# A change to a kernel

A Trainium2 kernel in raw Bass. Each change is traced through the code before it is run; then its result is given, and at the end why.

## The inputs

The reference program's inputs, by name, type and shape:

~~~text
x: float32 [64, 32, 512]
ctx_1024: float32 [64, 257, 512]
L0_xattn_ln_gamma: float32 [512]
L0_xattn_ln_beta: float32 [512]
L0_xattn_w_q: float32 [512, 1024]
L0_xattn_w_kv: float32 [512, 2048]
L0_xattn_w_out: float32 [1024, 512]
L0_xattn_b_out: float32 [512]
L0_xattn_gate: float32 [1]
L0_attn_W_Q: float32 [512, 512]
L0_attn_W_K: float32 [512, 512]
L0_attn_W_V: float32 [512, 512]
L0_ffn_w_gate: int32 [1536, 512]
L0_ffn_w_up: int32 [1536, 512]
L0_ffn_w_down: int32 [512, 1536]
~~~

## The kernel

This version passes the check below. Parts that the changes do not touch are left out, as marked.

~~~python
from contextlib import ExitStack
import concourse.bass as bass
from concourse import mybir
ALU = mybir.AluOpType
ACT = mybir.ActivationFunctionType
F32 = mybir.dt.float32
F32R = mybir.dt.float32r
AX_X = mybir.AxisListType.X
P = 128
EPS = 1e-5
class Count:
    def __init__(self, sem, per, credit=0):
        self.sem, self.per, self.credit = sem, per, credit
    def at(self, turn, n):
        first = turn if isinstance(turn, int) else turn.min_val
        assert first * self.per + self.credit + n > 0
        return turn * self.per + (self.credit + n)
class Chain:
    def __init__(self, eng, sem, turn, per):
        self.eng, self.sem, self.turn, self.per, self.n = eng, sem, turn, per, 0
    def step(self, ins):
        self.n += 1
        ins.then_inc(self.sem, 1)
        self.eng.wait_ge(self.sem, self.turn * self.per + self.n)
class Scope:
    def __init__(self, nc, ctx, name):
        self.nc, self.ctx, self.name = nc, ctx, name
    def sb(self, name, shape, dt=F32):
        return self.ctx.enter_context(self.nc.sbuf_tensor(f"{self.name}_{name}", shape, dt))
    def pair(self, name, shape):
        return self.sb(name + "_hi", shape, F32R), self.sb(name + "_lo", shape, F32R)
# ... lines 32 to 35 left out
    def count(self, name, per, credit=0):
        return Count(self.sem(name), per, credit)
def f32(ap):
    return ap.bitcast(F32)
def three(pe, out, lhs, rhs, start, stop):
    pe.matmul(out, lhs[0], rhs[0], start=start, stop=False)
    pe.matmul(out, lhs[0], rhs[1], start=False, stop=False)
    return pe.matmul(out, lhs[1], rhs[0], start=False, stop=stop)
def load_split(nc, name, pieces, width, dt=F32, scale=1.0):
    RING = 6
    with ExitStack() as ctx:
        s = Scope(nc, ctx, name)
        raw = [s.sb(f"raw{i}", [P, width], dt) for i in range(RING)]
# ... lines 49 to 52 left out
        def _(sp):
            for n, (src, hi, lo) in enumerate(pieces):
                if n >= RING:
                    sp.wait_ge(lo_done, n - RING + 1)
                sp.dma_start(raw[n % RING][:, :], src).then_inc(loaded[n % RING], 16)
        @block.scalar
        def _(act):
            for n, (src, hi, lo) in enumerate(pieces):
                act.wait_ge(loaded[n % RING], 16 * (n // RING + 1))
                act.activation(hi, raw[n % RING][:, :], ACT.Copy, scale=scale).then_inc(hi_done, 1)
        @block.vector
        def _(dve):
            for n, (src, hi, lo) in enumerate(pieces):
                dve.wait_ge(loaded[n % RING], 16 * (n // RING + 1))
                dve.wait_ge(hi_done, n + 1)
                dve.scalar_tensor_tensor(lo, raw[n % RING][:, :], scale, f32(hi), ALU.mult,
                                         ALU.subtract).then_inc(lo_done, 1)
def norm_moments(dve, chain, src, stats, moments, shifted, tiles, asked):
    for i in range(tiles):
        ins = dve.bn_stats(stats[:, i, :], src[:, i, :])
    chain.step(ins)
    dve.memset(shifted[:, 0:tiles], EPS)
    for i in range(tiles):
        ins = dve.bn_aggr(moments[:, i, :], stats[:, i, :])
    chain.step(ins)
    dve.tensor_tensor(shifted[:, 0:tiles], shifted[:, 0:tiles], moments[:, 0:tiles, 1], ALU.add)\
        .then_inc(asked.sem, 1)
def norm_scale(dve, dst, src, moments, rstd, tiles):
    for i in range(tiles):
# ... lines 82 to 88 stand in the diff
    N = TT * P
    TURNS = tokens // N
    with ExitStack() as ctx:
        s = Scope(nc, ctx, "q")
        w = s.pair("wq", [P, DC * inner])
        wsrc = wq.rearrange("(c p) n -> c p n", p=P)
        pieces = []
        for c in range(DC):
            for h in range(inner // dim):
                a = c * inner + h * dim
                pieces.append((wsrc[c, :, h * dim:(h + 1) * dim], w[0][:, a:a + dim], w[1][:, a:a + dim]))
        load_split(nc, "qw", pieces, dim)
        wt = [t[:, :].rearrange("p (c n) -> p c n", c=DC) for t in w]
        xin, xn, xn2 = s.sb("xin", [P, TT, dim]), s.sb("xn", [P, TT, dim]), s.sb("xn2", [P, TT, dim])
        stats, moments = s.sb("stats", [P, TT, 6]), s.sb("moments", [P, TT, 2])
        shifted, rstd, power = s.sb("shifted", [P, TT]), s.sb("rstd", [P, TT]), s.sb("power", [P, TT])
        ident = s.sb("ident", [P, P])
        g, b = s.sb("gamma", [P, DC]), s.sb("beta", [P, DC])
        affine = s.sb("affine", [P, DC, N])
        xT = s.pair("xT", [P, DC, N])
        q = s.pair("q", [P, PAIRS, N])
        ps = s.psum()
# ... lines 111 to 115 left out
        turned, affine_done = s.count("turned", DC), s.count("affine_done", DC, 0)
        xhi_done, xlo_done = s.count("xhi_done", DC), s.count("xlo_done", DC)
        q_ready, qhi_done, qlo_done = s.count("q_ready", PAIRS), s.count("qhi_done", PAIRS), s.count("qlo_done", PAIRS)
        block = ctx.enter_context(nc.Block())
        @block.sync
        def _(sp):
            sp.dma_start(ident[:, :], identity).then_inc(once, 16)
            sp.dma_start(g[:, :], gamma).then_inc(once, 16)
            sp.dma_start(b[:, :], beta).then_inc(once, 16)
            with sp.Fori(0, TURNS) as t:
                sp.wait_ge(normed.sem, normed.at(t, 0))
                sp.dma_start(xin[:, :, :], x[bass.ds(t * N, N), :].rearrange("(i p) d -> p i d", p=P))\
# ... lines 128 to 137 left out
        def _(dve):
            dve.sem_inc(normed.sem, 1)
            dve.wait_ge(once, 48)
            with dve.Fori(0, TURNS) as t:
# ... lines 142 to 149 left out
                for c in range(DC):
                    dve.wait_ge(turned.sem, turned.at(t, c + 1))
                    dve.tensor_scalar(affine[:, c, :], ps[:, c, :], g[:, c:c + 1], b[:, c:c + 1],
                                      ALU.mult, ALU.add).then_inc(affine_done.sem, 1)
                for c in range(DC):
                    dve.wait_ge(xhi_done.sem, xhi_done.at(t, c + 1))
                    dve.tensor_tensor(xT[1][:, c, :], affine[:, c, :], f32(xT[0][:, c, :]), ALU.subtract)\
                        .then_inc(xlo_done.sem, 1)
                for j in range(PAIRS):
                    dve.wait_ge(qhi_done.sem, qhi_done.at(t, j + 1))
                    dve.scalar_tensor_tensor(q[1][:, j, :], ps[:, 4 + j % 4, :], scale, f32(q[0][:, j, :]),
                                             ALU.mult, ALU.subtract).then_inc(qlo_done.sem, 1)
        @block.scalar
        def _(act):
            act.sem_inc(q_stored.sem, 32)
            with act.Fori(0, TURNS) as t:
                for c in range(DC):
                    act.wait_ge(affine_done.sem, affine_done.at(t, c + 1))
                    act.activation(xT[0][:, c, :], affine[:, c, :], ACT.Copy).then_inc(xhi_done.sem, 1)
                for j in range(PAIRS):
                    act.wait_ge(q_ready.sem, q_ready.at(t, j + 1))
                    if j == 0:
                        act.wait_ge(q_stored.sem, q_stored.at(t, 0))
                    act.activation(q[0][:, j, :], ps[:, 4 + j % 4, :], ACT.Copy, scale=scale)\
# ... lines 174 to 181 stand in the diff
        def _(pe):
            pe.wait_ge(once, 48)
            with pe.Fori(0, TURNS) as t:
                pe.wait_ge(normed.sem, normed.at(t, 1))
                for c in range(DC):
                    for i in range(TT):
                        mm = pe.transpose(ps[:, c, i * P:(i + 1) * P], xn2[:, i, c * P:(c + 1) * P], ident[:, :])
                    mm.then_inc(turned.sem, 1)
                pe.wait_ge(xlo_done.sem, xlo_done.at(t, DC))
                for j in range(PAIRS):
                    if j >= 4:
                        pe.wait_ge(qlo_done.sem, qlo_done.at(t, j - 3))
                    for c in range(DC):
# ... lines 195 to 205 stand in the diff
    KT = SK // P
    SKE = SK + 1
    HT = P // SQ
    TILES = heads // HT
    HE = inner // heads
    assert SK == KT * P + 1 and TILES == 4 and DC == 4 and KT == 2
    with ExitStack() as ctx:
        s = Scope(nc, ctx, "x")
        wk = s.pair("wk", [P, PAIRS * dim])
        w_v = s.pair("wv", [P, DC * inner])
        wk_src, wv_src = wkT.rearrange("(j p) d -> j p d", p=P), wv.rearrange("(c p) n -> c p n", p=P)
        pieces = [(wk_src[j], wk[0][:, j * dim:(j + 1) * dim], wk[1][:, j * dim:(j + 1) * dim]) for j in range(PAIRS)]
        for c in range(DC):
            for h in range(inner // dim):
                a = c * inner + h * dim
                pieces.append((wv_src[c, :, h * dim:(h + 1) * dim], w_v[0][:, a:a + dim], w_v[1][:, a:a + dim]))
        load_split(nc, "xw", pieces, dim)
        wk = [a[:, :].rearrange("p (j d) -> p j d", j=PAIRS) for a in wk]
# ... lines 224 to 230 stand in the diff
        prob = s.sb("prob", [P, TILES, SKE])
        pT = s.pair("pT", [P, KT, heads * SQ])
# ... lines 233 to 255 stand in the diff
        mixed = s.count("mixed", GB * DC, 2 * DC)
# ... lines 257 to 263 stand in the diff
        @block.sync
        def _(sp):
            sp.dma_start(ident[:, :], identity).then_inc(once, 16)
            sp.wait_ge(cleared, 1)
            with sp.Fori(0, TURNS) as t:
                def load_context(b):
                    sp.wait_ge(Tlo_done.sem, Tlo_done.at(t, b))
                    sp.dma_start(raw_T[:, :, :], ctx_T[t * GB + b].rearrange("(c p) k -> p c k", p=P))\
                        .then_inc(T_loaded.sem, 16)
# ... lines 273 to 286 stand in the diff
                for row, src in ((0, v_hi), (32, v_lo), (64, v_hi)):
                    sp.dma_start(f32(last_v[row:row + GB, :]), src[bass.ds(t * GB, GB), :]).then_inc(v_loaded.sem, 16)
                for b in range(2, GB):
# ... lines 290 to 304 stand in the diff
                    pool.tensor_tensor(cT[b % 2][1][:, :, 0:SK], raw_T[:, :, :], f32(cT[b % 2][0][:, :, 0:SK]),
                                       ALU.subtract).then_inc(Tlo_done.sem, 1)
# ... lines 307 to 345 stand in the diff
                    for i in range(TILES):
# ... lines 347 to 393 stand in the diff
        @block.vector
# ... lines 395 to 419 stand in the diff
                        dve.tensor_tensor(pT[1][:, k, :], ps[:, T_BANK[k], :], f32(pT[0][:, k, :]), ALU.subtract)\
                            .then_inc(pT_lo.sem, 1)
                    dve.wait_ge(last_hi.sem, last_hi.at(t, b + 1))
                    dve.wait_ge(last_copy.sem, last_copy.at(t, b + 1))
                    dve.tensor_tensor(last_p[64:64 + GB, :, b, :],
                                      ps[0:GB, L_BANK, :].rearrange("p (h q) -> p h q", q=SQ),
                                      f32(last_p[0:GB, :, b, :]), ALU.subtract).then_inc(last_lo.sem, 1)
                def split_mixed(b):
                    for c in range(DC):
                        dve.wait_ge(mixed_hi.sem, mixed_hi.at(t, b * DC + c + 1))
# ... lines 430 to 450 stand in the diff
                    act.wait_ge(scores_ready.sem, scores_ready.at(t, (b - 1) * TILES))
                    act.activation(cT[b % 2][0][:, :, 0:SK], raw_T[:, :, :], ACT.Copy).then_inc(Thi_done.sem, 1)
                def split_n(b):
# ... lines 454 to 502 stand in the diff
    with ExitStack() as ctx:
        s = Scope(nc, ctx, "v")
        lT = s.pair("lT", [P, DC, B])
        raw = s.sb("raw", [P, DC, B])
        v = s.pair("v", [B, inner])
        ps = s.psum()
        loaded, hi_done, lo_done, ready = s.sem("loaded"), s.sem("hi_done"), s.sem("lo_done"), s.sem("ready")
        vhi_done, vlo_done, stored = s.sem("vhi_done"), s.sem("vlo_done"), s.sem("stored")
        block = ctx.enter_context(nc.Block())
        acc = ps[0:B, 0:2, :]
        @block.sync
        def _(sp):
            sp.dma_start(raw[:, :, :], last_T.rearrange("(c p) b -> p c b", p=P)).then_inc(loaded, 16)
            sp.wait_ge(vhi_done, 1)
            sp.dma_start(v_hi, f32(v[0][:, :])).then_inc(stored, 16)
            sp.wait_ge(vlo_done, 1)
            sp.dma_start(v_lo, f32(v[1][:, :])).then_inc(stored, 16)
            sp.wait_ge(stored, 32)
        @block.scalar
        def _(act):
            act.wait_ge(loaded, 16)
            act.activation(lT[0][:, :, :], raw[:, :, :], ACT.Copy).then_inc(hi_done, 1)
            act.wait_ge(ready, 2)
            act.activation(v[0][:, :].rearrange("p (h n) -> p h n", h=2), acc, ACT.Copy).then_inc(vhi_done, 1)
        @block.vector
        def _(dve):
            dve.wait_ge(hi_done, 1)
            dve.tensor_tensor(lT[1][:, :, :], raw[:, :, :], f32(lT[0][:, :, :]), ALU.subtract).then_inc(lo_done, 1)
            dve.wait_ge(vhi_done, 1)
            dve.tensor_tensor(v[1][:, :].rearrange("p (h n) -> p h n", h=2), acc,
                              f32(v[0][:, :]).rearrange("p (h n) -> p h n", h=2), ALU.subtract).then_inc(vlo_done, 1)
        @block.tensor
        def _(pe):
            pe.wait_ge(lo_done, 1)
            for h in range(2):
                for c in range(DC):
                    mm = three(pe, ps[0:B, h, :], [a[:, c, :] for a in lT],
                               [a[:, c, h * 512:(h + 1) * 512] for a in w_v], c == 0, c == DC - 1)
                mm.then_inc(ready, 1)
def head_attention(nc, x, out_w, bias, gate, wqkv, o_hi, o_lo, qkv, mixed_dram, x2, identity, block_mask):
    tokens, dim = x.shape
    PAIRS, DC, TT = out_w.shape[0] // P, dim // P, 4
    TURNS = tokens // (TT * P)
    H, HD = 16, dim // 16
    GT = P // H
    GROUPS = P // GT
    with ExitStack() as ctx:
# ... lines 550 to 553 left out
        for src, dst in [(out_w, wo)] + list(zip(wqkv, w3)):
# ... lines 555 to 572 left out
        bias_b, gate_b, tanh_b = s.sb("bias", [P, dim]), s.sb("gate", [P, 1]), s.sb("tanh", [P, 1])
# ... lines 574 to 576 left out
        ps = s.psum()
        Y, V, XT, OUT, Q, K, W = 0, 0, 1, 1, 2, 3, 4
# ... lines 579 to 602 left out
        def _(pool):
            pool.memset(power[:, :], -0.5).then_inc(power_set, 1)
            pool.wait_ge(power_set, 1)
            with pool.Fori(0, TURNS) as t:
                for i in range(TT):
# ... lines 608 to 613 left out
                    pool.dma_start(xin[i % 2][:, :], x[bass.ds(n, P), :]).then_inc(in_loaded[i % 2].sem, 16)
# ... lines 615 to 620 left out
        def _(sp):
            for dst, src in ((ident[:, :], identity), (mask[:, :], block_mask),
                             (bias_b[:, :], bias.partition_broadcast(P)), (gate_b[:, :], gate.partition_broadcast(P))):
                sp.dma_start(dst, src).then_inc(once, 16)
            with sp.Fori(0, TURNS) as t:
# ... lines 626 to 628 left out
                for i in range(TT + 2):
# ... lines 630 to 633 left out
                    if i < TT:
                        for k, (src, done) in enumerate(((vs, v_done), (ks, k_done), (qs, q_done))):
                            sp.wait_ge(done.sem, done.at(t, i + 1))
# ... lines 637 to 649 left out
            sp.wait_ge(x2_stored.sem, 16 + TURNS * x2_stored.per)
        @block.tensor
        def _(pe):
            pe.sem_inc(y_ready.sem, 2)
            pe.sem_inc(out_ready.sem, 1)
            pe.wait_ge(once, 64)
            with pe.Fori(0, TURNS) as t:
                for i in range(TT + 1):
                    if i < TT:
                        pe.wait_ge(in_loaded[i % 2].sem, in_loaded[i % 2].at(t, 48 * (i // 2 + 1)))
                        pe.wait_ge(v_done.sem, v_done.at(t, i))
                        for j in range(PAIRS):
                            mm = three(pe, ps[:, Y, :], [a[:, j, :] for a in oT[i % 2]], [a[:, j, :] for a in wo],
                                       j == 0, j == PAIRS - 1)
                        mm.then_inc(y_ready.sem, 1)
                    if i > 0:
                        pe.wait_ge(rows_read.sem, rows_read.at(t, 48 * i))
                        for k, bank, done in ((0, K, k_turned), (1, Q, q_turned)):
                            for u in range(4):
                                mm = pe.transpose(ps[:, bank, u * P:(u + 1) * P],
# ... lines 670 to 672 left out
                    if i < TT:
                        pe.wait_ge(normed.sem, normed.at(t, i + 1))
                        pe.wait_ge(out_done.sem, out_done.at(t, max(i - 1, 0)))
                        for c in range(DC):
                            mm = pe.transpose(ps[:, XT, c * P:(c + 1) * P], xn[:, 0, c * P:(c + 1) * P], ident[:, :])
                        mm.then_inc(x_turned.sem, 1)
                    if i > 0:
                        pe.wait_ge(qT_done.sem, qT_done.at(t, i))
                        pe.wait_ge(kT_done.sem, kT_done.at(t, i))
                        for r in range(4):
                            g = slice(r * HD, (r + 1) * HD)
                            for u in range(4):
                                mm = pe.matmul(ps[:, W + r, u * P:(u + 1) * P], kT[g, u, :], qT[g, u, :],
                                               start=True, stop=True)
                            mm.then_inc(dots_ready.sem, 1)
                    if i < TT:
                        pe.wait_ge(xlo_done.sem, xlo_done.at(t, i + 1))
                        for k, bank, done in ((1, K, k_ready), (0, Q, q_ready), (2, V, v_ready)):
                            if k == 2:
                                pe.wait_ge(y_free.sem, y_free.at(t, i + 1))
                            for c in range(DC):
                                mm = three(pe, ps[:, bank, :], [a[:, c * P:(c + 1) * P] for a in xT],
                                           [a[:, c, :] for a in w3[k]], c == 0, c == DC - 1)
                            mm.then_inc(done.sem, 1)
                    if i > 0:
                        pe.wait_ge(masked.sem, masked.at(t, 4 * i))
                        for g in range(GROUPS):
                            u, r = divmod(g, 4)
                            mm = pe.matmul(ps[:, OUT, g * HD:(g + 1) * HD], weights[:, r, u * P:(u + 1) * P],
# ... lines 702 to 733 left out
        def _(dve):
# ... lines 735 to 739 left out
            with dve.Fori(0, TURNS) as t:
                chain = Chain(dve, chain_sem, t, DVE_STEPS)
                for i in range(TT + 2):
                    if i < TT:
# ... lines 744 to 752 left out
                        src = here[:, :].rearrange("p (i d) -> p i d", i=1)
# ... lines 754 to 771 left out
                    if i < TT:
# ... lines 773 to 782 left out
                        dve.tensor_tensor(qs[:, :].rearrange("p (h e) -> p h e", h=H),
                                          ps[:, Q, :].rearrange("p (h e) -> p h e", h=H),
                                          qmax[:, :].rearrange("p (h e) -> p h e", e=1).to_broadcast([P, H, HD]),
                                          ALU.subtract).then_inc(q_shift.sem, 1)
# ... lines 787 to 792 left out
                        dve.tensor_tensor(ks[:, :].rearrange("p (h e) -> p h e", h=H),
                                          ks[:, :].rearrange("p (h e) -> p h e", h=H),
                                          inv[:, H:].rearrange("p (h e) -> p h e", h=1).to_broadcast([P, H, HD]),
                                          ALU.mult).then_inc(k_done.sem, 1)
                        dve.tensor_tensor(qs[:, :].rearrange("p (h e) -> p h e", h=H),
                                          qs[:, :].rearrange("p (h e) -> p h e", h=H),
                                          inv[:, 0:H].rearrange("p (h e) -> p h e", e=1).to_broadcast([P, H, HD]),
                                          ALU.mult).then_inc(q_done.sem, 1)
# ... lines 801 to 805 left out
def gated_mlp(nc, x2, wg, wu, wd, out, identity, scale):
    tokens, dim = x2.shape
    hidden = wg.shape[1]
    DC, HC, TT = dim // P, hidden // P, 4
    N = TT * P
    TURNS = tokens // N
    with ExitStack() as ctx:
# ... lines 813 to 816 left out
        for src, dst in ((wg, w_g), (wu, w_u), (wd, w_d)):
# ... lines 818 to 833 left out
        ps = s.psum()
# ... lines 835 to 839 left out
        turned, xhi_done, xlo_done = s.count("turned", DC), s.count("xhi_done", DC), s.count("xlo_done", DC)
# ... lines 841 to 847 left out
        def _(sp):
            sp.dma_start(ident[:, :], identity).then_inc(once, 16)
# ... lines 850 to 856 left out
            sp.wait_ge(stored.sem, 16 + 16 * TURNS)
# ... lines 858 to 865 left out
        def _(dve):
            dve.sem_inc(y_done.sem, 1)
# ... lines 868 to 891 left out
        def _(act):
            act.sem_inc(stored.sem, 16)
            with act.Fori(0, TURNS) as t:
                for c in range(DC):
                    act.wait_ge(turned.sem, turned.at(t, c + 1))
                    act.activation(xT[0][:, c, :], ps[:, c, :], ACT.Copy).then_inc(xhi_done.sem, 1)
                for k in range(HC):
# ... lines 899 to 905 left out
                    act.activation(h[k % 2][0][:, :], h32[:, :], ACT.Copy).then_inc(hhi_done.sem, 1)
        @block.tensor
        def _(pe):
            pe.wait_ge(once, 16)
            with pe.Fori(0, TURNS) as t:
                pe.wait_ge(normed.sem, normed.at(t, 1))
                pe.wait_ge(y_done.sem, y_done.at(t, 0))
                for c in range(DC):
                    for i in range(TT):
                        mm = pe.transpose(ps[:, c, i * P:(i + 1) * P], xn[:, i, c * P:(c + 1) * P], ident[:, :])
                    mm.then_inc(turned.sem, 1)
                pe.wait_ge(xlo_done.sem, xlo_done.at(t, DC))
                for k in range(HC + 1):
                    if k < HC:
                        if k >= 2:
                            pe.wait_ge(h_done.sem, h_done.at(t, k - 1))
                        for w, bank, done in ((w_g, 4, gate_ready), (w_u, 5, up_ready)):
                            for c in range(DC):
                                mm = three(pe, ps[:, bank + 2 * (k % 2), :], [a[:, c, k * P:(k + 1) * P] for a in w],
                                           [a[:, c, :] for a in xT], c == 0, c == DC - 1)
                            mm.then_inc(done.sem, 1)
                    if k > 0:
                        pe.wait_ge(hlo_done.sem, hlo_done.at(t, k))
                        for i in range(TT):
                            mm = three(pe, ps[:, i, :], [a[:, i * P:(i + 1) * P] for a in h[(k - 1) % 2]],
                                       [a[:, k - 1, :] for a in w_d], k == 1, k == HC)
                        mm.then_inc(down_done.sem if k < HC else y_ready.sem, 1)
def build(nc, x, ctx_nat, ctx_T, last_T, gamma, beta, wq, wkT, wv, w_out, b_out, gate, aq, ak, av, wg, wu, wd,
          identity, block_mask, out):
    tokens, dim = x.shape
    inner = wq.shape[1]
# ... lines 937 to 948 stand in the diff
    import numpy as np
    import concourse.bacc as bacc
    from concourse.bass_utils import run_bass_kernel_spmd
    a = {k: np.asarray(v) for k, v in inputs.items()}
    B, SQ, dim = a["x"].shape
    inner = a["L0_xattn_w_q"].shape[1]
    ctx = a["ctx_1024"]
    w_kv = a["L0_xattn_w_kv"]
    heads = 16
    laid = {
        "x": a["x"].reshape(B * SQ, dim),
        "ctx_nat": ctx,
        "ctx_T": ctx.transpose(0, 2, 1),
        "last_T": ctx[:, -1, :].T,
        "gamma": a["L0_xattn_ln_gamma"].reshape(-1, P).T,
        "beta": a["L0_xattn_ln_beta"].reshape(-1, P).T,
        "wq": a["L0_xattn_w_q"],
        "wkT": w_kv[:, :inner].T,
        "wv": w_kv[:, inner:],
# ... lines 968 to 976 left out
        "identity": np.eye(P, dtype=np.float32),
        "block_mask": np.kron(np.eye(P // heads, dtype=np.float32), np.ones((heads, heads), np.float32)),
# ... lines 979 to 981 left out
    aps = {k: nc.dram_tensor(k, v.shape, mybir.dt.from_np(v.dtype), kind="ExternalInput").ap() for k, v in laid.items()}
    out = nc.dram_tensor("out", [B * SQ, dim], F32, kind="ExternalOutput").ap()
    build(nc, out=out, **aps)
    r = run_bass_kernel_spmd(nc, [laid], core_ids=[0])
    return r.results[0]["out"].reshape(B, SQ, dim)
~~~

## The check

Each version is built for the chip and then run in the instruction-level simulator with its race detector on. The run must end, and the outputs must be finite and agree with the reference within bounds. A version can fail by a data race, a semaphore race, a deadlock, NaN or inf, wrong values, a read of memory that it has not written, or a refusal by the build. The simulator fills memory that was never written with NaN and refuses most reads of bytes that still belong to an earlier tile.

## Change 1, to the kernel above

~~~diff
--- before.py
+++ after.py
@@ -82,7 +82,7 @@
         ins = dve.tensor_scalar(dst[:, i, :], src[:, i, :], moments[:, i, 0:1], rstd[:, i:i + 1],
                                 ALU.subtract, ALU.mult)
     return ins
-def project_queries(nc, x, gamma, beta, wq, q_hi, q_lo, identity, scale):
+def project_queries(nc, x, gamma, beta, wq, q_dram, identity, scale):
     tokens, dim = x.shape
     inner = wq.shape[1]
     DC, PAIRS, TT = dim // P, inner // P, 4
@@ -174,8 +174,8 @@
                         .then_inc(qhi_done.sem, 1)
                 act.wait_ge(qhi_done.sem, qhi_done.at(t, PAIRS))
                 act.wait_ge(qlo_done.sem, qlo_done.at(t, PAIRS))
-                for dst, src in ((q_hi, q[0]), (q_lo, q[1])):
-                    act.dma_start(dst[:, :, bass.ds(t * N, N)].rearrange("j p n -> p j n"), f32(src[:, :, :]))\
+                for part in range(2):
+                    act.dma_start(q_dram[:, :, part, bass.ds(t * N, N)], f32(q[part][:, :, :]))\
                         .then_inc(q_stored.sem, 16)
             act.wait_ge(q_stored.sem, 32 * TURNS + 32)
         @block.tensor
@@ -195,11 +195,11 @@
                         mm = three(pe, ps[:, 4 + j % 4, :], [a[:, c, j * P:(j + 1) * P] for a in wt],
                                    [a[:, c, :] for a in xT], c == 0, c == DC - 1)
                     mm.then_inc(q_ready.sem, 1)
-def cross_attention(nc, ctx_nat, ctx_T, last_T, wkT, wv, q_hi, q_lo, v_hi, v_lo, o_hi, o_lo, identity, heads):
+def cross_attention(nc, ctx_nat, ctx_T, last_T, wkT, wv, q_dram, v_hi, v_lo, o_hi, o_lo, identity, heads):
     B, SK, dim = ctx_nat.shape
     inner = wv.shape[1]
     DC, PAIRS = dim // P, inner // P
-    tokens = q_hi.shape[2]
+    tokens = q_dram.shape[3]
     SQ = tokens // B
     GB = P // SQ
     TURNS = B // GB
@@ -224,7 +224,7 @@
         w_v = [a[:, :].rearrange("p (c n) -> p c n", c=DC) for a in w_v]
         last_values(nc, last_T, w_v, v_hi, v_lo)
         fold = s.pair("fold", [P, DC, GB, heads * SQ])
-        qz = [s.pair(f"qz{i}", [P, 2, P]) for i in range(2)]
+        qz = [s.sb(f"qz{i}", [P, 2, 2, 2, P], F32R) for i in range(2)]
         raw_n, raw_T = s.sb("raw_n", [P, KT, dim]), s.sb("raw_T", [P, DC, SK])
         cn = [s.pair(f"cn{i}", [P, KT, dim]) for i in range(2)]
         cT = [s.pair(f"cT{i}", [P, DC, SKE]) for i in range(2)]
@@ -233,23 +233,23 @@
         last_p = s.sb("last_p", [P, heads, GB, SQ], F32R)
         last_v = s.sb("last_v", [P, inner], F32R)
         last_z = s.sb("last_z", [P, GB, TILES, GB])
-        o = s.pair("o", [P, PAIRS, P])
+        o = [s.pair(f"o{i}", [P, 2, P]) for i in range(2)]
         ident = s.sb("ident", [P, P])
         negmax, total, share = s.sb("negmax", [P, TILES]), s.sb("total", [P, TILES]), s.sb("share", [P, TILES])
         ps = s.psum()
         S_BANK, T_BANK, L_BANK, M_BANK = (0, 1, 2, 5), (3, 4), 5, (6, 7)
         FOLD_BANK, O_BANK = (3, 4, 6, 7), (0, 1, 2, 5)
         once, cleared, act_cleared = s.sem("once"), s.sem("cleared"), s.sem("act_cleared")
-        qz_loaded = [s.count(f"qz_loaded{i}", 64 * PAIRS // 2) for i in range(2)]
+        qz_loaded = [s.count(f"qz_loaded{i}", 32 * PAIRS // 4) for i in range(2)]
         v_loaded = s.count("v_loaded", 48)
         n_loaded, T_loaded = s.count("n_loaded", 16 * GB), s.count("T_loaded", 16 * GB)
         nhi_done, Thi_done = s.count("nhi_done", GB), s.count("Thi_done", GB)
         nlo_done, Tlo_done = s.count("nlo_done", GB, 1), s.count("Tlo_done", GB, 1)
-        fold_ready = s.count("fold_ready", 2 * PAIRS, 4)
+        fold_ready = s.count("fold_ready", 2 * PAIRS, 8)
         fold_hi, fold_lo = s.count("fold_hi", 2 * PAIRS), s.count("fold_lo", 2 * PAIRS)
         scores_ready = s.count("scores_ready", GB * TILES, 2 * TILES)
         max_done, exp_done = s.count("max_done", GB * TILES), s.count("exp_done", GB * TILES)
-        share_done, probs_ready = s.count("share_done", GB), s.count("probs_ready", GB)
+        share_done, probs_ready = s.count("share_done", GB * TILES), s.count("probs_ready", GB * TILES)
         turned, last_turned = s.count("turned", GB * KT), s.count("last_turned", GB)
         pT_hi, pT_lo = s.count("pT_hi", GB * KT), s.count("pT_lo", GB * KT)
         last_hi, last_copy, last_lo = s.count("last_hi", GB), s.count("last_copy", GB), s.count("last_lo", GB)
@@ -257,7 +257,8 @@
         mixed_hi, mixed_lo = s.count("mixed_hi", GB * DC), s.count("mixed_lo", GB * DC)
         o_ready = s.count("o_ready", PAIRS, 1)
         o_hi_done, o_lo_done = s.count("o_hi_done", 2 * PAIRS), s.count("o_lo_done", 2 * PAIRS, 1)
-        o_stored, o_free = s.count("o_stored", 32), s.count("o_free", 1, 1)
+        o_stored = s.count("o_stored", 32 * PAIRS // 2, 64)
+        SCORES_AFTER = {3: (0,), 5: (1,), 7: (2, 3)}
         block = ctx.enter_context(nc.Block())
         def pair_of_heads(a, j, u):
             return a[:, 2 * u:2 * u + 2, :, 2 * j * SQ:2 * (j + 1) * SQ].rearrange("p c b n -> p (c b) n")
@@ -273,14 +274,14 @@
                     sp.wait_ge(nlo_done.sem, nlo_done.at(t, b))
                     sp.dma_start(raw_n[:, :, :], ctx_nat[t * GB + b, 0:KT * P, :].rearrange("(k p) d -> p k d", p=P))\
                         .then_inc(n_loaded.sem, 16)
-                for j in range(PAIRS):
-                    sp.wait_ge(fold_ready.sem, fold_ready.at(t, 2 * (j - 1)))
-                    for dst, src in zip(qz[j % 2], (q_hi, q_lo)):
-                        for h in range(2):
-                            sp.dma_start(f32(dst[h * HE:(h + 1) * HE, h, :]),
-                                         src[j, h * HE:(h + 1) * HE, bass.ds(t * P, P)])\
-                                .then_inc(qz_loaded[j % 2].sem, 16)
-                    if j == 1:
+                for j in range(0, PAIRS, 2):
+                    q = qz[j // 2 % 2]
+                    sp.wait_ge(fold_ready.sem, fold_ready.at(t, 2 * (j - 2)))
+                    for h in range(2):
+                        r = slice(h * HE, (h + 1) * HE)
+                        sp.dma_start(f32(q[r, :, :, h, :]), q_dram[r, j:j + 2, :, bass.ds(t * P, P)])\
+                            .then_inc(qz_loaded[j // 2 % 2].sem, 16)
+                    if j == 2:
                         load_context(0)
                 load_context(1)
                 sp.wait_ge(o_ready.sem, o_ready.at(t, 0))
@@ -290,15 +291,13 @@
                     load_context(b)
         @block.gpsimd
         def _(pool):
-            for ap in [last_z[:, :, :, :]]:
-                pool.memset(ap, 0.0)
-            for ap in [last_p[:, :, :, :], last_v[:, :]] + [a[:, :, :] for q in qz for a in q] +\
+            pool.memset(last_z[:, :, :, :], 0.0)
+            for ap in [last_p[:, :, :, :], last_v[:, :]] + [q[:, :, :, :, :] for q in qz] +\
                       [a[:, :, SK:SKE] for c in cT for a in c]:
                 last = pool.memset(f32(ap), 0.0)
             last.then_inc(cleared, 1)
             pool.sem_inc(nlo_done.sem, 1)
             pool.sem_inc(Tlo_done.sem, 1)
-            pool.sem_inc(o_free.sem, 1)
             with pool.Fori(0, TURNS) as t:
                 for b in range(GB):
                     pool.wait_ge(Thi_done.sem, Thi_done.at(t, b + 1))
@@ -307,39 +306,48 @@
                     pool.wait_ge(nhi_done.sem, nhi_done.at(t, b + 1))
                     pool.tensor_tensor(cn[b % 2][1][:, :, :], raw_n[:, :, :], f32(cn[b % 2][0][:, :, :]),
                                        ALU.subtract).then_inc(nlo_done.sem, 1)
-                pool.wait_ge(o_hi_done.sem, o_hi_done.at(t, 2 * PAIRS))
-                pool.wait_ge(o_lo_done.sem, o_lo_done.at(t, 2 * PAIRS))
-                for dst, src in zip((o_hi, o_lo), o):
-                    pool.dma_start(dst[:, :, bass.ds(t * P, P)].rearrange("j p n -> p j n"), f32(src[:, :, :]))\
-                        .then_inc(o_stored.sem, 16)
-                pool.wait_ge(o_stored.sem, o_stored.at(t, 32))
-                pool.sem_inc(o_free.sem, 1)
         @block.tensor
         def _(pe):
-            pe.sem_inc(fold_ready.sem, 4)
+            pe.sem_inc(fold_ready.sem, 8)
             pe.sem_inc(o_ready.sem, 1)
             pe.sem_inc(scores_ready.sem, 2 * TILES)
             pe.sem_inc(mixed.sem, 2 * DC)
             pe.wait_ge(once, 16)
             pe.wait_ge(cleared, 1)
             with pe.Fori(0, TURNS) as t:
+                def fold_pair(j):
+                    q = qz[j // 2 % 2]
+                    if j % 2 == 0:
+                        pe.wait_ge(qz_loaded[j // 2 % 2].sem, qz_loaded[j // 2 % 2].at(t, 32 * (j // 4 + 1)))
+                    for u in range(2):
+                        n = 2 * j + u
+                        if n >= 4:
+                            pe.wait_ge(fold_lo.sem, fold_lo.at(t, n - 3))
+                        for c in (2 * u, 2 * u + 1):
+                            mm = three(pe, ps[:, FOLD_BANK[n % 4], (c % 2) * 256:(c % 2) * 256 + 256],
+                                       [a[:, j, c * P:(c + 1) * P] for a in wk],
+                                       [q[:, j % 2, part].rearrange("p h (b q) -> p b h q", b=GB) for part in range(2)],
+                                       True, True)
+                        mm.then_inc(fold_ready.sem, 1)
+                def score_tile(b, i):
+                    for c in range(DC):
+                        mm = three(pe, ps[:, S_BANK[i], 0:SKE],
+                                   [a[:, c, b, i * P:(i + 1) * P] for a in fold],
+                                   [a[:, c, :] for a in cT[b % 2]], c == 0, c == DC - 1)
+                    mm.then_inc(scores_ready.sem, 1)
                 def scores(b):
                     pe.wait_ge(Tlo_done.sem, Tlo_done.at(t, b + 1))
                     for i in range(TILES):
-                        if b > 0:
-                            pe.wait_ge(exp_done.sem, exp_done.at(t, (b - 1) * TILES + i + 1))
-                            if S_BANK[i] == L_BANK:
-                                pe.wait_ge(last_copy.sem, last_copy.at(t, b))
-                                pe.wait_ge(last_lo.sem, last_lo.at(t, b))
-                        for c in range(DC):
-                            mm = three(pe, ps[:, S_BANK[i], 0:SKE],
-                                       [a[:, c, b, i * P:(i + 1) * P] for a in fold],
-                                       [a[:, c, :] for a in cT[b % 2]], c == 0, c == DC - 1)
-                        mm.then_inc(scores_ready.sem, 1)
+                        pe.wait_ge(exp_done.sem, exp_done.at(t, (b - 1) * TILES + i + 1))
+                        if S_BANK[i] == L_BANK:
+                            pe.wait_ge(last_copy.sem, last_copy.at(t, b))
+                            pe.wait_ge(last_lo.sem, last_lo.at(t, b))
+                        score_tile(b, i)
                 def turn_probs(b):
-                    pe.wait_ge(probs_ready.sem, probs_ready.at(t, b + 1))
                     for k in range(KT):
                         for i in range(TILES):
+                            if k == 0:
+                                pe.wait_ge(probs_ready.sem, probs_ready.at(t, b * TILES + i + 1))
                             mm = pe.transpose(ps[:, T_BANK[k], i * P:(i + 1) * P], prob[:, i, k * P:(k + 1) * P],
                                               ident[:, :])
                         mm.then_inc(turned.sem, 1)
@@ -347,47 +355,44 @@
                         mm = pe.transpose(ps[0:GB, L_BANK, i * P:(i + 1) * P], last_z[:, b, i, :], ident[:, :])
                     mm.then_inc(last_turned.sem, 1)
                 def mix(b):
-                    pe.wait_ge(pT_lo.sem, pT_lo.at(t, (b + 1) * KT))
                     pe.wait_ge(nlo_done.sem, nlo_done.at(t, b + 1))
                     for c in range(DC):
                         if b > 0 or c >= 2:
                             pe.wait_ge(mixed_lo.sem, mixed_lo.at(t, b * DC + c - 1))
                         for k in range(KT):
+                            if c == 0:
+                                pe.wait_ge(pT_lo.sem, pT_lo.at(t, b * KT + k + 1))
                             mm = three(pe, ps[:, M_BANK[c % 2], :],
                                        [a[:, k, c * P:(c + 1) * P] for a in cn[b % 2]],
                                        [a[:, k, :] for a in pT], k == 0, k == KT - 1)
                         mm.then_inc(mixed.sem, 1)
                 for j in range(PAIRS):
-                    pe.wait_ge(qz_loaded[j % 2].sem, qz_loaded[j % 2].at(t, 64 * (j // 2 + 1)))
-                    for u in range(2):
-                        n = 2 * j + u
-                        if n >= 4:
-                            pe.wait_ge(fold_lo.sem, fold_lo.at(t, n - 3))
-                        for c in (2 * u, 2 * u + 1):
-                            mm = three(pe, ps[:, FOLD_BANK[n % 4], (c % 2) * 256:(c % 2) * 256 + 256],
-                                       [a[:, j, c * P:(c + 1) * P] for a in wk],
-                                       [a[:, :, :].rearrange("p h (b q) -> p b h q", b=GB) for a in qz[j % 2]], True, True)
-                        mm.then_inc(fold_ready.sem, 1)
-                pe.wait_ge(fold_lo.sem, fold_lo.at(t, 2 * PAIRS))
-                pe.wait_ge(o_lo_done.sem, o_lo_done.at(t, 0))
-                for b in range(GB + 1):
-                    if b > 0:
-                        turn_probs(b - 1)
+                    fold_pair(j)
+                    for i in SCORES_AFTER.get(j, ()):
+                        pe.wait_ge(fold_lo.sem, fold_lo.at(t, 4 * (i + 1)))
+                        if i == 0:
+                            pe.wait_ge(Tlo_done.sem, Tlo_done.at(t, 1))
+                            pe.wait_ge(o_lo_done.sem, o_lo_done.at(t, 0))
+                        score_tile(0, i)
+                for b in range(1, GB + 1):
+                    turn_probs(b - 1)
                     if b < GB:
                         scores(b)
-                    if b > 0:
-                        mix(b - 1)
-                pe.wait_ge(v_loaded.sem, v_loaded.at(t, 48))
-                pe.wait_ge(last_copy.sem, last_copy.at(t, GB))
-                pe.wait_ge(last_lo.sem, last_lo.at(t, GB))
-                pe.wait_ge(mixed_lo.sem, mixed_lo.at(t, GB * DC))
+                    mix(b - 1)
                 for j in range(PAIRS):
                     if j >= 4:
                         pe.wait_ge(o_lo_done.sem, o_lo_done.at(t, 2 * (j - 3)))
                     out = ps[:, O_BANK[j % 4], 0:2 * P]
                     for c in range(DC):
+                        if j == 0:
+                            pe.wait_ge(mixed_lo.sem, mixed_lo.at(t, (GB - 1) * DC + c + 1))
                         three(pe, out, [a[:, c, j * P:(j + 1) * P] for a in w_v],
-                              [a[:, c, :, 2 * j * SQ:2 * (j + 1) * SQ].rearrange("p b (h q) -> p h b q", h=2) for a in fold], c == 0, False)
+                              [a[:, c, :, 2 * j * SQ:2 * (j + 1) * SQ].rearrange("p b (h q) -> p h b q", h=2)
+                               for a in fold], c == 0, False)
+                    if j == 0:
+                        pe.wait_ge(v_loaded.sem, v_loaded.at(t, 48))
+                        pe.wait_ge(last_copy.sem, last_copy.at(t, GB))
+                        pe.wait_ge(last_lo.sem, last_lo.at(t, GB))
                     pe.matmul(out, last_v[:, j * P:(j + 1) * P],
                               last_p[:, 2 * j:2 * j + 2, :, :].rearrange("p h b q -> p h (b q)"),
                               start=False, stop=True).then_inc(o_ready.sem, 1)
@@ -395,25 +400,18 @@
         def _(dve):
             dve.sem_inc(o_lo_done.sem, 1)
             with dve.Fori(0, TURNS) as t:
-                for n in range(2 * PAIRS):
-                    j, u = divmod(n, 2)
-                    dve.wait_ge(fold_hi.sem, fold_hi.at(t, n + 1))
-                    hi, lo = (pair_of_heads(a, j, u) for a in fold)
-                    dve.tensor_tensor(lo, ps[:, FOLD_BANK[n % 4], :].rearrange("p (c n) -> p c n", n=2 * SQ), f32(hi),
-                                      ALU.subtract).then_inc(fold_lo.sem, 1)
-                def softmax(b):
-                    for i in range(TILES):
-                        dve.wait_ge(scores_ready.sem, scores_ready.at(t, b * TILES + i + 1))
-                        dve.tensor_reduce(negmax[:, i:i + 1], ps[:, S_BANK[i], 0:SK], AX_X, ALU.max, negate=True)\
-                            .then_inc(max_done.sem, 1)
-                    dve.wait_ge(exp_done.sem, exp_done.at(t, (b + 1) * TILES))
-                    dve.reciprocal(share[:, :], total[:, :]).then_inc(share_done.sem, 1)
-                    dve.wait_ge(share_done.sem, share_done.at(t, b + 1))
-                    dve.tensor_tensor(last_z[:, b, :, b], prob[:, :, SK - 1], share[:, :], ALU.mult)
-                    for i in range(TILES):
-                        last = dve.tensor_scalar(prob[:, i, 0:KT * P], prob[:, i, 0:KT * P], share[:, i:i + 1], None,
-                                                 ALU.mult)
-                    last.then_inc(probs_ready.sem, 1)
+                def row_max(b, i):
+                    dve.wait_ge(scores_ready.sem, scores_ready.at(t, b * TILES + i + 1))
+                    dve.tensor_reduce(negmax[:, i:i + 1], ps[:, S_BANK[i], 0:SK], AX_X, ALU.max, negate=True)\
+                        .then_inc(max_done.sem, 1)
+                def normalise(b, i):
+                    dve.wait_ge(exp_done.sem, exp_done.at(t, b * TILES + i + 1))
+                    dve.reciprocal(share[:, i:i + 1], total[:, i:i + 1]).then_inc(share_done.sem, 1)
+                    dve.wait_ge(share_done.sem, share_done.at(t, b * TILES + i + 1))
+                    dve.tensor_scalar(last_z[:, b, i, b:b + 1], prob[:, i, SK - 1:SK], share[:, i:i + 1], None,
+                                      ALU.mult)
+                    dve.tensor_scalar(prob[:, i, 0:KT * P], prob[:, i, 0:KT * P], share[:, i:i + 1], None,
+                                      ALU.mult).then_inc(probs_ready.sem, 1)
                 def split_probs(b):
                     for k in range(KT):
                         dve.wait_ge(pT_hi.sem, pT_hi.at(t, b * KT + k + 1))
@@ -430,21 +428,36 @@
                         dve.tensor_tensor(fold[1][:, c, b, :], ps[:, M_BANK[c % 2], :], f32(fold[0][:, c, b, :]),
                                           ALU.subtract)\
                             .then_inc(mixed_lo.sem, 1)
-                for b in range(GB + 1):
-                    if b > 0:
-                        split_probs(b - 1)
+                for j in range(PAIRS):
+                    for u in range(2):
+                        n = 2 * j + u
+                        dve.wait_ge(fold_hi.sem, fold_hi.at(t, n + 1))
+                        hi, lo = (pair_of_heads(a, j, u) for a in fold)
+                        dve.tensor_tensor(lo, ps[:, FOLD_BANK[n % 4], :].rearrange("p (c n) -> p c n", n=2 * SQ),
+                                          f32(hi), ALU.subtract).then_inc(fold_lo.sem, 1)
+                    for i in SCORES_AFTER.get(j, ()):
+                        row_max(0, i)
+                        if i > 0:
+                            normalise(0, i - 1)
+                normalise(0, TILES - 1)
+                for b in range(1, GB + 1):
+                    split_probs(b - 1)
                     if b < GB:
-                        softmax(b)
-                    if b > 0:
-                        split_mixed(b - 1)
+                        for i in range(TILES):
+                            row_max(b, i)
+                            if i > 0:
+                                normalise(b, i - 1)
+                        normalise(b, TILES - 1)
+                    split_mixed(b - 1)
                 for j in range(PAIRS):
                     dve.wait_ge(o_hi_done.sem, o_hi_done.at(t, 2 * j + 2))
                     for h in range(2):
                         r = slice(h * HE, (h + 1) * HE)
-                        dve.tensor_tensor(o[1][r, j, :], ps[r, O_BANK[j % 4], h * P:(h + 1) * P],
-                                          f32(o[0][r, j, :]), ALU.subtract).then_inc(o_lo_done.sem, 1)
+                        dve.tensor_tensor(o[j // 2 % 2][1][r, j % 2, :], ps[r, O_BANK[j % 4], h * P:(h + 1) * P],
+                                          f32(o[j // 2 % 2][0][r, j % 2, :]), ALU.subtract).then_inc(o_lo_done.sem, 1)
         @block.scalar
         def _(act):
+            act.sem_inc(o_stored.sem, 64)
             with act.Fori(0, TURNS) as t:
                 def split_T(b):
                     act.wait_ge(T_loaded.sem, T_loaded.at(t, 16 * (b + 1)))
@@ -454,49 +467,64 @@
                     act.wait_ge(n_loaded.sem, n_loaded.at(t, 16 * (b + 1)))
                     act.wait_ge(mixed.sem, mixed.at(t, (b - 1) * DC))
                     act.activation(cn[b % 2][0][:, :, :], raw_n[:, :, :], ACT.Copy).then_inc(nhi_done.sem, 1)
-                for n in range(2 * PAIRS):
-                    if n == 8:
-                        split_T(0)
+                def exps(b, i):
+                    act.wait_ge(max_done.sem, max_done.at(t, b * TILES + i + 1))
+                    act.activation(prob[:, i, 0:SK], ps[:, S_BANK[i], 0:SK], ACT.Exp,
+                                   bias=negmax[:, i:i + 1], accum_out=total[:, i:i + 1]).then_inc(exp_done.sem, 1)
+                def store_out(m):
+                    act.wait_ge(o_lo_done.sem, o_lo_done.at(t, 4 * (m + 1)))
+                    act.wait_ge(o_hi_done.sem, o_hi_done.at(t, 4 * (m + 1)))
+                    for dst, src in zip((o_hi, o_lo), o[m % 2]):
+                        act.dma_start(dst[2 * m:2 * m + 2, :, bass.ds(t * P, P)].rearrange("j p n -> p j n"),
+                                      f32(src[:, :, :])).then_inc(o_stored.sem, 16)
+                split_T(0)
+                for j in range(PAIRS):
+                    for u in range(2):
+                        n = 2 * j + u
+                        act.wait_ge(fold_ready.sem, fold_ready.at(t, n + 1))
+                        act.activation(pair_of_heads(fold[0], j, u),
+                                       ps[:, FOLD_BANK[n % 4], :].rearrange("p (c n) -> p c n", n=2 * SQ), ACT.Copy)\
+                            .then_inc(fold_hi.sem, 1)
+                    for i in SCORES_AFTER.get(j, ()):
+                        exps(0, i)
+                    if j == 4:
                         split_n(0)
-                    j, u = divmod(n, 2)
-                    act.wait_ge(fold_ready.sem, fold_ready.at(t, n + 1))
-                    act.activation(pair_of_heads(fold[0], j, u),
-                                   ps[:, FOLD_BANK[n % 4], :].rearrange("p (c n) -> p c n", n=2 * SQ), ACT.Copy)\
-                        .then_inc(fold_hi.sem, 1)
-                split_T(1)
-                split_n(1)
-                for b in range(GB + 1):
-                    if b > 0:
-                        for k in range(KT):
-                            act.wait_ge(turned.sem, turned.at(t, (b - 1) * KT + k + 1))
-                            act.activation(pT[0][:, k, :], ps[:, T_BANK[k], :], ACT.Copy).then_inc(pT_hi.sem, 1)
-                        act.wait_ge(last_turned.sem, last_turned.at(t, b))
-                        row = ps[0:GB, L_BANK, :].rearrange("p (h q) -> p h q", q=SQ)
-                        act.activation(last_p[0:GB, :, b - 1, :], row, ACT.Copy).then_inc(last_hi.sem, 1)
-                        act.activation(last_p[32:32 + GB, :, b - 1, :], row, ACT.Copy).then_inc(last_copy.sem, 1)
-                    if 0 < b < GB - 1:
+                    if j == 6:
+                        split_T(1)
+                for b in range(1, GB + 1):
+                    for k in range(KT):
+                        act.wait_ge(turned.sem, turned.at(t, (b - 1) * KT + k + 1))
+                        act.activation(pT[0][:, k, :], ps[:, T_BANK[k], :], ACT.Copy).then_inc(pT_hi.sem, 1)
+                    act.wait_ge(last_turned.sem, last_turned.at(t, b))
+                    row = ps[0:GB, L_BANK, :].rearrange("p (h q) -> p h q", q=SQ)
+                    act.activation(last_p[0:GB, :, b - 1, :], row, ACT.Copy).then_inc(last_hi.sem, 1)
+                    act.activation(last_p[32:32 + GB, :, b - 1, :], row, ACT.Copy).then_inc(last_copy.sem, 1)
+                    if b == 1:
+                        split_n(1)
+                    if b < GB - 1:
                         split_T(b + 1)
                     if b < GB:
                         for i in range(TILES):
-                            act.wait_ge(max_done.sem, max_done.at(t, b * TILES + i + 1))
-                            act.activation(prob[:, i, 0:SK], ps[:, S_BANK[i], 0:SK], ACT.Exp,
-                                           bias=negmax[:, i:i + 1], accum_out=total[:, i:i + 1])\
-                                .then_inc(exp_done.sem, 1)
-                    if b > 0:
-                        for c in range(DC):
-                            act.wait_ge(mixed.sem, mixed.at(t, (b - 1) * DC + c + 1))
-                            act.activation(fold[0][:, c, b - 1, :], ps[:, M_BANK[c % 2], :], ACT.Copy)\
-                                .then_inc(mixed_hi.sem, 1)
-                        if b + 1 < GB:
-                            split_n(b + 1)
+                            exps(b, i)
+                    for c in range(DC):
+                        act.wait_ge(mixed.sem, mixed.at(t, (b - 1) * DC + c + 1))
+                        act.activation(fold[0][:, c, b - 1, :], ps[:, M_BANK[c % 2], :], ACT.Copy)\
+                            .then_inc(mixed_hi.sem, 1)
+                    if b + 1 < GB:
+                        split_n(b + 1)
                 for j in range(PAIRS):
+                    m = j // 2
                     act.wait_ge(o_ready.sem, o_ready.at(t, j + 1))
-                    if j == 0:
-                        act.wait_ge(o_free.sem, o_free.at(t, 0))
+                    if j % 2 == 0:
+                        act.wait_ge(o_stored.sem, o_stored.at(t, 32 * (m - 1)))
                     for h in range(2):
                         r = slice(h * HE, (h + 1) * HE)
-                        act.activation(o[0][r, j, :], ps[r, O_BANK[j % 4], h * P:(h + 1) * P], ACT.Copy)\
+                        act.activation(o[m % 2][0][r, j % 2, :], ps[r, O_BANK[j % 4], h * P:(h + 1) * P], ACT.Copy)\
                             .then_inc(o_hi_done.sem, 1)
+                    if j % 2 == 1 and m > 0:
+                        store_out(m - 1)
+                store_out(PAIRS // 2 - 1)
+            act.wait_ge(o_stored.sem, 64 + TURNS * o_stored.per)
 def last_values(nc, last_T, w_v, v_hi, v_lo):
     dim, B = last_T.shape
     DC, inner = w_v[0].shape[1], w_v[0].shape[2]
@@ -937,12 +965,13 @@
     B = ctx_nat.shape[0]
     def scratch(name, shape, dt=F32):
         return nc.dram_tensor(name, shape, dt, kind="Internal").ap()
-    q_hi, q_lo, o_hi, o_lo = (scratch(n, [inner // P, P, tokens]) for n in ("q_hi", "q_lo", "o_hi", "o_lo"))
+    q_dram = scratch("q", [P, inner // P, 2, tokens])
+    o_hi, o_lo = (scratch(n, [inner // P, P, tokens]) for n in ("o_hi", "o_lo"))
     v_hi, v_lo = (scratch(n, [B, inner]) for n in ("v_hi", "v_lo"))
     qkv, mixed, x2 = scratch("qkv", [3, tokens, dim]), scratch("mixed", [tokens, dim]), scratch("x2", [tokens, dim])
     HEADS = 16
-    project_queries(nc, x, gamma, beta, wq, q_hi, q_lo, identity, (inner // HEADS) ** -0.5)
-    cross_attention(nc, ctx_nat, ctx_T, last_T, wkT, wv, q_hi, q_lo, v_hi, v_lo, o_hi, o_lo, identity, HEADS)
+    project_queries(nc, x, gamma, beta, wq, q_dram, identity, (inner // HEADS) ** -0.5)
+    cross_attention(nc, ctx_nat, ctx_T, last_T, wkT, wv, q_dram, v_hi, v_lo, o_hi, o_lo, identity, HEADS)
     head_attention(nc, x, w_out, b_out, gate, (aq, ak, av), o_hi, o_lo, qkv, mixed, x2, identity, block_mask)
     gated_mlp(nc, x2, wg, wu, wd, out, identity, 1.0 / 127.0)
 def kernel(**inputs):
~~~

### Trace

1. The diff, hunk by hunk.
- `project_queries`: `q_hi`/`q_lo` become `q_dram` [P, PAIRS, 2, tokens], with two stores on `q_stored`.
- `cross_attention` set-up: `qz` becomes two [P,2,2,2,P] tiles, and `o` two pairs of [P,2,P]. Counts change for `qz_loaded`, `fold_ready`, `share_done`, `probs_ready`, `o_stored`. `o_free` goes; `SCORES_AFTER` is new.
- Sync: q loads by twos of `j`.
- Pool: new memset list; the output stores and their waits leave.
- PE: `fold_pair`, `score_tile`, early scores for b=0, finer waits in `turn_probs`, `mix` and the output projection.
- DVE: `row_max` and `normalise` per tile; `o[j // 2 % 2]`.
- ACT: `exps`, `store_out`, moved `split_T`/`split_n`, waits on `o_stored`.
- `build`: the scratch layout.

2. Sizes. TILES == 4 with 16 heads gives HT=4, SQ=32, GB=4. The fold's 512 columns over 64 per pair give PAIRS=8. `qz` grows from 1024 to 2048 words per partition and `o` shrinks from 2048 to 1024, so space is unchanged.

3. Does `q_dram` match its accesses? The store `q_dram[:, :, part, bass.ds(t * N, N)]` is [128,8,512], as is `q[part]`. The load takes [64,2,2,128] into `q[r, :, :, h, :]`, also [64,2,2,128]. Partitions come from dim 0. The half of each `h` plane that is not loaded is zero from the memset, and Sync waits on `cleared` first. This agrees.

4. Can a q load overwrite a tile still in use? The wait is `fold_ready.at(t, 2 * (j - 2))`, per 16, credit 8. At t=0, j=0 it asks 4 against 8 preset. At t=1, j=0 it asks 20, which is 8 plus 12 folds; folds 8 to 11 were the last of `qz[0]`. j=4 asks 4 folds of this turn, which are pairs 0 and 1. Each load adds 32; PE waits 32 at j=0, 64 at j=4, per turn 64. The next load of a tile is issued only after its folds, so every PE wait needs both DMAs in full. Closed.

5. Are early scores fed? Tile i reads columns 128i to 128i+127, thus pairs 2i and 2i+1, n up to 4i+3. `fold_lo.at(t, 4 * (i + 1))` covers it. The banks are 0,1,2,5 against fold banks 3,4,6,7. The earlier output reads of 0,1,2,5 end under `o_lo_done.at(t, 0)`, taken at i=0. Tile 3 waits for fold 16, which frees banks 3 and 4 for the transposes.

6. Is there a cycle around j=3 to 7? ACT's first `split_T(0)` needs `load_context(0)`, which Sync issues at j=2 after previous-turn waits only. DVE's `row_max(0,0)` follows folds 6 and 7, while PE needs only four lo folds. At j=5 DVE's `normalise(0,0)` needs `exps(0,0)`, issued by ACT after j=3. At j=7 DVE completes folds 14 and 15 before `row_max(0,2)`. `split_T(1)` at j=6 needs `load_context(1)`, whose T load follows fold 8 and Tlo 1; its n load needs nlo 1, served by `split_n(0)` at j=4. At b=1 `split_n(1)` precedes `split_T(2)`, so pool's alternating T, n order is served. No cycle appears.

7. Per-tile softmax. `normalise` writes `share[:, i:i + 1]`, waits `share_done`, then reads it. `probs_ready` is raised by the last instruction for tile i, and PE waits for every i in the k=0 round. ACT rewrites `prob` for b only after both `turned` counts of b-1. DVE rewrites `negmax[i]` after `exp_done` of the same tile. These hold.

8. Finer PE waits. `mix` takes pT_lo for k=0 and k=1 at c=0; later c follow on PE. The output projection at j=0 takes `mixed_lo` 13 to 16 one c at a time before reading that c of `fold`, and takes `last_copy`/`last_lo` before the first `last_p` read and before bank 5 at j=3. Banks 0 to 2 are free because the final `turn_probs` waited on `probs_ready`. Closed.

9. Output stores. `store_out(m)` issues two ACT DMAs of 16 each on the single `o_stored`, per 128, credit 64. The guard is `act.wait_ge(o_stored.sem, o_stored.at(t, 32 * (m - 1)))` at even j. Turn 0: m=0 asks 32 with 64 preset; m=1 asks 64. Store 0 is issued at j=3. m=2 asks 96, with only store 0 outstanding, so it is exact. Store 1 is issued at j=5; m=3 asks 128, again exact with one store outstanding.

10. Is that still so at the turn's edge? Store 2 is issued at j=7, then `store_out(PAIRS // 2 - 1)` issues store 3 with no `o_stored` wait between them. The value goes from 128 towards 192 with both in flight. Turn 1, m=0 asks 128+64-32 = 160, meaning store 2, because `o[0]` is about to be rewritten. But 32 increments can be 16 from store 2 and 16 from store 3, or any other mix of the engines' +1 writes.

11. Could something else order it? In turn 1 ACT waits on `T_loaded`, `fold_ready`, `turned` and others, none of which depends on store completion. The old pool `o_stored.at(t, 32)` waited for everything each turn and left with its block. The Trainium skill's page on DMA bandwidth and descriptors says completion is not FIFO per issuing engine, and that two in-flight DMAs sharing one semaphore can satisfy a wait meant for the first. It asks for one semaphore per in-flight slot. So the wait for 160 is not tied to store 2, and `o[0][0]` may be rewritten while store 2 reads it.

12. Does a second turn exist? TURNS is B // 4. `project_queries` works in 512 tokens, 16 batches, so B is at least 16 and TURNS at least 4. The ambiguous wait is met from turn 1 on.

13. Weighing. Fold, score, softmax and load counts close. The one open place is `o_stored` at j=0 of turns after the first: one count, two stores in flight, a threshold halfway. Elapsed time makes a wrong value unlikely, but a detector that follows increments would report the wait itself before any data effect. The forecast is a semaphore race.

Verdict before the run: it fails with a semaphore race (chance of passing: 25 in 100).

### Result

The version failed with a semaphore race.

~~~text
SemaphoreRace: Activation (I-2176) waits for semaphore $171 x_o_stored >= 160, which can be met by Activation (I-2230) (incremented it to 144), Activation (I-2231) (incremented it to 160) and also by Activation (I-2238) (incremented it to 176), Activation (I-2239) (incremented it to 192): on hardware the wait may pass after either.
~~~

## Trying a fix

Step 10 found it: `x_o_stored >= 160` is turn 1's `m=0` guard. I-2230 and I-2231 are store 2 (144, 160); I-2238 and I-2239 are store 3 (176, 192). The single `o_stored` is the slip; each `o` tile needs its own count.

~~~diff
--- before.py
+++ after.py
@@ -258,5 +258,5 @@
         o_ready = s.count("o_ready", PAIRS, 1)
         o_hi_done, o_lo_done = s.count("o_hi_done", 2 * PAIRS), s.count("o_lo_done", 2 * PAIRS, 1)
-        o_stored = s.count("o_stored", 32 * PAIRS // 2, 64)
+        o_stored = [s.count(f"o_stored{i}", 32 * PAIRS // 4, 32) for i in range(2)]
         SCORES_AFTER = {3: (0,), 5: (1,), 7: (2, 3)}
         block = ctx.enter_context(nc.Block())
@@ -458,5 +458,6 @@
         @block.scalar
         def _(act):
-            act.sem_inc(o_stored.sem, 64)
+            for done in o_stored:
+                act.sem_inc(done.sem, 32)
             with act.Fori(0, TURNS) as t:
                 def split_T(b):
@@ -477,5 +478,5 @@
                     for dst, src in zip((o_hi, o_lo), o[m % 2]):
                         act.dma_start(dst[2 * m:2 * m + 2, :, bass.ds(t * P, P)].rearrange("j p n -> p j n"),
-                                      f32(src[:, :, :])).then_inc(o_stored.sem, 16)
+                                      f32(src[:, :, :])).then_inc(o_stored[m % 2].sem, 16)
                 split_T(0)
                 for j in range(PAIRS):
@@ -517,5 +518,5 @@
                     act.wait_ge(o_ready.sem, o_ready.at(t, j + 1))
                     if j % 2 == 0:
-                        act.wait_ge(o_stored.sem, o_stored.at(t, 32 * (m - 1)))
+                        act.wait_ge(o_stored[m % 2].sem, o_stored[m % 2].at(t, 32 * (m // 2)))
                     for h in range(2):
                         r = slice(h * HE, (h + 1) * HE)
@@ -525,5 +526,6 @@
                         store_out(m - 1)
                 store_out(PAIRS // 2 - 1)
-            act.wait_ge(o_stored.sem, 64 + TURNS * o_stored.per)
+            for done in o_stored:
+                act.wait_ge(done.sem, 32 + TURNS * done.per)
 def last_values(nc, last_T, w_v, v_hi, v_lo):
     dim, B = last_T.shape
~~~

Each tile is stored twice a turn, so its count rises by 64 from a credit of 32. Turn 1, `m=0` asks 96, which needs stores 0 and 2 in full; `m=2` asks 128. The next store of that tile is issued after the wait, so no surplus increment can meet it. The new risks are one more semaphore and a fault elsewhere that the first message hid; the other counts of the trace close, so passing is likely. Chance of passing: 88 in 100.

The patched version passed the check.

The run confirms that two counts, with the credit, increments, guard and final wait moved together, pass the whole check; it was not run on a chip. The patch cures the fault: each guard now names the stores of its own tile. It undoes no part of the change and keeps stores 2 and 3 in flight together, at the price of one more semaphore. Separate counts are not the only cure, though the text before the run says that each tile needs its own: on the single `o_stored`, a guard for 192 at turn 1's `m=0` would take in stores 2 and 3 and leave no increment uncounted, but it would also make `o[0]` wait for store 3. That form was not run.

## Why change 1 failed

The deciding rule is that a wait for part of the DMA increments on a semaphore holds only if every DMA increment that it does not count is ordered after the wait, or after the increments that it counts. The two last stores of a turn had neither order. Before the change, Pool's `o_stored.at(t, 32)` took in both stores of a turn before `o_free` let `o` be rewritten, so no store was left uncounted.

On a chip the fault is real. The Trainium skill's DMA page says engines finish independently and two in-flight DMAs on one semaphore can satisfy a wait meant for the first, so `o[0]` could be rewritten while store 2 reads it. With most of a turn between, it is likely rare; not run.

The trace in hindsight. The forecast was right: a semaphore race was named, and steps 10 and 11 decided it. Step 12 inferred several turns from the 512-token loop of `project_queries`; the reported wait confirms that turn 1 is reached. The patched version keeps the fold, score, softmax and load code of steps 4 to 8 and passes, so the check found no second fault behind the first.

To carry over. When a change splits one store per turn into several over two buffers in a loop, carry each buffer-free wait across the turn's edge: if two DMAs counting on its semaphore can be in flight when it asks for only one of them, and the other's increments are ordered neither after the wait nor after the counted ones, let the wait take in both or give each buffer its own semaphore.
